# A change to a kernel

A Trainium2 kernel in raw Bass. Each change is traced through the code before it is run; then its result is given, and at the end why.

## The inputs

From the reference program:

~~~python
kernel_name = 'mk_conv_attn_hybrid_d4_conv_nchw384_r4_535f80'
~~~

The reference program's inputs, by name, type and shape:

~~~text
x: float32 [16, 96, 16, 16]
L0_conv_w_qkv: float32 [288, 96]
L0_conv_w_dw: float32 [288, 1, 3, 3]
L0_conv_w_proj: float32 [96, 96]
L0_conv_temperature: float32 [1, 8, 1, 1]
L1_conv_pw_w: float32 [96, 96]
L1_conv_pw_g: float32 [96]
L1_conv_pw_b: float32 [96]
L1_conv_pw_m: float32 [96]
L1_conv_pw_v: float32 [96]
L1_conv_dwk_w: float32 [96, 1, 13, 13]
L1_conv_dwk_g: float32 [96]
L1_conv_dwk_b: float32 [96]
L1_conv_dwk_m: float32 [96]
L1_conv_dwk_v: float32 [96]
L1_conv_dw1_w: float32 [96]
L1_conv_dw1_g: float32 [96]
L1_conv_dw1_b: float32 [96]
L1_conv_dw1_m: float32 [96]
L1_conv_dw1_v: float32 [96]
L2_attn_qkv_w: float32 [288, 96]
L2_attn_proj_w: float32 [96, 96]
L2_attn_proj_b: float32 [96]
L2_attn_temperature: float32 [6, 1, 1]
L2_ffn_gate_w: float32 [96, 4]
L2_ffn_gate_b: float32 [4]
L2_ffn_w1: float32 [4, 96, 384]
L2_ffn_b1: float32 [4, 384]
L2_ffn_w2: float32 [4, 384, 96]
L2_ffn_b2: float32 [4, 96]
L3_attn_w_qkv: float32 [96, 288]
L3_attn_w_proj: float32 [96, 96]
L3_attn_b_proj: float32 [96]
L3_ffn_gate_w: float32 [96, 4]
L3_ffn_gate_b: float32 [4]
L3_ffn_w1: float32 [4, 96, 384]
L3_ffn_b1: float32 [4, 384]
L3_ffn_w2: float32 [4, 384, 96]
L3_ffn_b2: float32 [4, 96]
~~~

## The kernel

This version passes the check below. Parts that the changes do not touch are left out, as marked.

~~~python
from contextlib import ExitStack
import concourse.bass as bass
from concourse import mybir
F32 = mybir.dt.float32
BF16 = mybir.dt.bfloat16
ALU = mybir.AluOpType
ACT = mybir.ActivationFunctionType
AX = mybir.AxisListType
P = 128
B, C, HH, WW = 16, 96, 16, 16
N = HH * WW
T = B * N
NT = T // P
TPI = N // P
PAIRS = B // 2
GN_CH = 3
CA_H, CA_D = 8, 12
H, D = 6, 16
VD = D + 1
E, HID = 4, 384
# ... lines 21 to 44 left out
class Link:
    def __init__(self, eng, sem, base=0):
        self.eng, self.sem, self.base, self.n = eng, sem, base, 0
    def __call__(self, ins):
        self.n += 1
        ins.then_inc(self.sem, 1)
        self.eng.wait_ge(self.sem, self.base + self.n)
# ... lines 52 to 54 left out
    def sb(name, shape, dt=F32):
        return ctx.enter_context(nc.sbuf_tensor(name, shape, dt))
    m = Names()
    m.ps = ctx.enter_context(nc.psum_tensor("ps", [P, 8, 512], F32))
    m.ident = sb("ident", [P, P])
    m.ident_b = sb("ident_b", [P, P], BF16)
# ... lines 61 to 65 left out
    m.headmask = sb("headmask", [C, H])
    m.before = sb("before", [P, 4, E, E])
# ... lines 68 to 70 left out
    m.tok = sb("tok", [P, NT, C])
    m.chan = sb("chan", [C + 1, T])
    m.mv = sb("mv", [P, NT, 2])
# ... lines 74 to 89 left out
        f.gate = sb(f"gate{l}", [C + 1, E])
        f.w1 = sb(f"w1_{l}", [C, E, HID])
# ... lines 92 to 100 left out
    m.s_const, s_pool, s_vecT, s_vecS, s_rstd = (sem(n) for n in ("constants", "pool_own", "vectors_turned", "vectors_kept", "bn_rstd"))
# ... lines 102 to 176 left out
        def _(pe):
            pe.wait_ge(m.s_const, 1)
            pe.wait_ge(s_vec, 16 * n_vec)
            nc.tensor.transpose(m.ps[0:C, 0, 0:NV], m.vecrows[:, :], m.ident[0:NV, 0:NV]).then_inc(s_vecT, 1)
            pe.wait_ge(s_mat, 16 * 7)
            for k, f in enumerate(m.ffn):
                nc.tensor.transpose(m.ps[:, 1, 16 * k:16 * k + E * HC], f.b1rows[:, :],
                                    m.ident[0:E * HC, 0:E * HC]).then_inc(s_vecT, 1)
            pe.wait_ge(s_fold, 2)
            for k in range(NM):
                nc.tensor.transpose(m.ps[0:C + 1, 2 + k // 5, C * (k % 5):C * (k % 5 + 1)], m.raw[:, k, :],
                                    m.ident[0:C, 0:C]).then_inc(s_wps, 1)
# ... lines 189 to 227 left out
def channel_attention(nc, m, sem):
    s_st, s_gm, s_gdve, s_grs, s_xn = (sem(n) for n in ("gn_means", "gn_psum", "gn_dve", "gn_rstd", "gn_done"))
    s_qkv, s_raw, s_ss = (sem(n) for n in ("ca_qkv", "ca_qkv_kept", "ca_squares"))
    s_tap = [sem(f"ca_tap{t}") for t in range(3)]
    s_rn, s_qk, s_tr, s_trs, s_sc, s_nm, s_ex, s_at, s_ap, s_aps, s_out, s_x1, s_pw, s_rc = (sem(n) for n in (
        "ca_norms", "ca_scaled", "ca_turned", "ca_turned_kept", "ca_scores", "ca_max", "ca_exp", "ca_attn",
        "ca_attnproj", "ca_attnproj_kept", "ca_out", "ca_x1", "ca_pool", "ca_recip"))
    ps = m.ps
    with ExitStack() as ctx:
        def sb(name, shape, dt=F32):
            return ctx.enter_context(nc.sbuf_tensor(name, shape, dt))
        st = sb("gn_stats", [C, B, 6])
        mv = sb("gn_mv", [C, B, 2])
        gm = sb("gn_gm", [C, 4, B])
        xn = sb("gn_x", [C, B, N])
# ... lines 243 to 252 left out
        at = sb("ca_at", [C, 2, 2, C])
        apT = sb("ca_apT", [C, 2, C])
        with nc.Block() as block:
            @block.gpsimd
            def _(pool):
                pool.wait_ge(s_gdve, 5)
                pool.tensor_scalar(gm[:, 3, :], gm[:, 3, :], 1e-5, 0.0, ALU.add, ALU.add).then_inc(s_pw, 1)
                pool.wait_ge(s_pw, 1)
                pool.tensor_tensor(gm[:, 1, :], gm[:, 3, :], m.power[0:C, 0:B], ALU.pow).then_inc(s_grs, 1)
                pool.wait_ge(s_ss, 2 * B)
                pool.tensor_scalar(ss[:, :, :], ss[:, :, :], 1e-24, 1e-24, ALU.max, ALU.max).then_inc(s_pw, 1)
                pool.wait_ge(s_pw, 2)
                pool.tensor_tensor(rn[:, :, :].rearrange("p b t -> p (b t)"), ss[:, :, :].rearrange("p b t -> p (b t)"),
                                   m.power[0:C, 0:2 * B], ALU.pow).then_inc(s_pw, 1)
                pool.wait_ge(s_pw, 3)
                pool.tensor_scalar(rn[:, :, 0], rn[:, :, 0], m.vec[:, V_T0:V_T0 + 1], 1.0, ALU.mult, ALU.mult).then_inc(s_rn, 1)
            @block.tensor
            def _(pe):
# ... lines 271 to 305 left out
            def _(act):
# ... lines 307 to 340 left out
            def _(dve):
# ... lines 342 to 364 left out
                with dve.Fori(0, PAIRS) as i:
                    for u in range(2):
                        dve.wait_ge(s_raw, i * 4 + 2 * u + 2)
                        for n, (dy, dx) in enumerate(taps):
                            y0, y1, x0, x1 = max(0, -dy), HH - max(0, dy), max(0, -dx), WW - max(0, dx)
                            k = 3 * (dy + 1) + dx + 1
                            for t in range(3):
# ... lines 372 to 381 left out
                                ins = nc.vector.scalar_tensor_tensor(
# ... lines 383 to 385 left out
                with dve.Fori(0, PAIRS) as i:
# ... lines 387 to 400 left out
                    for u in range(2):
                        dve.wait_ge(s_out, i * 2 + u + 1 + 1)
                        nc.vector.tensor_tensor(m.x1[0:C, bass.ds((2 * i + u) * N, N)], ps[0:C, 6 + u, 0:N],
                                                m.x[:, bass.ds(2 * i + u, 1), :].rearrange("p b n -> p (b n)"), ALU.add).then_inc(s_x1, 1)
                dve.wait_ge(s_x1, B)
def large_conv(nc, m, sem):
    s_win = [sem(f"cv_windows{k}") for k in range(3)]
    s_zero, s_bias, s_pw, s_pwk, s_ct, s_cin = (sem(n) for n in (
        "cv_zeroed", "cv_bias", "cv_pointwise", "cv_pointwise_kept", "cv_turned", "cv_columns"))
    s_cv, s_gl, s_bt, s_btk, s_cm, s_cmk, s_tm, s_tmk, s_st, s_mv = (sem(n) for n in (
        "cv_conv", "cv_gelu", "cv_back", "cv_back_kept", "cv_chan", "cv_chan_kept", "cv_tok", "cv_tok_kept", "cv_stats", "cv_mv"))
    ps = m.ps
    SLOTS = 3
    with ExitStack() as ctx:
        def sb(name, shape, dt=F32):
            return ctx.enter_context(nc.sbuf_tensor(name, shape, dt))
        win = sb("cv_win", [P, SLOTS, CG, WIN])
        rows = sb("cv_rows", [P, 2, C, WW])
# ... lines 419 to 422 left out
        st = sb("cv_st", [P, NT, 6])
        def load_windows(sp, g, k):
            for c in range(CG):
                sp.dma_start(win[WW * c:WW * (c + 1), k, c, :],
                             bass.AP(m.lines_d.tensor, g * (CG * LINE) + c * LINE, [[KW, WW], [1, WIN]])).then_inc(s_win[k], 16)
        with nc.Block() as block:
            @block.sync
            def _(sp):
                for c in range(CG):
                    sp.dma_start(cb[WW * c:WW * (c + 1), :], bass.AP(m.bias_d.tensor, c, [[0, WW], [CG, G]]),
                                 allow_slow_non_contiguous=True).then_inc(s_bias, 16)
                sp.wait_ge(s_zero, 1)
                for k in range(SLOTS):
                    load_windows(sp, k, k)
                with sp.Fori(1, G // SLOTS) as i:
                    for k in range(SLOTS):
                        sp.wait_ge(s_cv, i * SLOTS + (k + 1 - SLOTS))
                        load_windows(sp, i * SLOTS + k, k)
            @block.gpsimd
            def _(pool):
                pool.memset(win[:, :, :, :], 0.0).then_inc(s_zero, 1)
            @block.tensor
            def _(pe):
# ... lines 446 to 450 left out
                for g in range(G):
# ... lines 452 to 455 left out
                    for h in range(2):
                        k = 2 * (g % 2) + h
                        nc.tensor.transpose(ps[:, g // 2 % 4, P * k:P * (k + 1)],
                                            rows[:, h, CG * g:CG * (g + 1), :].rearrange("p c x -> p (c x)"),
                                            m.ident[:, :]).then_inc(s_ct, 1)
                pe.wait_ge(s_cin, G // 2)
                with pe.Fori(0, G // SLOTS) as i:
                    for k in range(SLOTS):
# ... lines 464 to 466 left out
                        for n, j in enumerate(order):
                            y0, y1 = max(0, R - j), HH - max(0, j - R)
                            ins = nc.tensor.matmul(
# ... lines 470 to 473 left out
                        ins.then_inc(s_cv, 1)
                for g in range(G):
# ... lines 476 to 478 left out
                    for h in range(2):
                        k = 2 * h + g % 2
                        nc.tensor.transpose(ps[:, g // 2 % 4, P * k:P * (k + 1)], gl[:, g, h, :], m.ident[:, :]).then_inc(s_bt, 1)
                pe.wait_ge(s_btk, G // 2)
                for h in range(2):
                    for x in range(WW):
                        nc.tensor.transpose(ps[0:C, 4 * h + x // 4, P * (x % 4):P * (x % 4 + 1)], back[:, h, WW - 1 - x, :],
                                            m.ident[:, :]).then_inc(s_cm, 1)
                pe.wait_ge(s_cmk, 8)
                for t in range(NT):
                    nc.tensor.transpose(ps[:, t // 4, C * (t % 4):C * (t % 4 + 1)], m.chan[0:C, P * t:P * (t + 1)],
                                        m.ident[0:C, 0:C]).then_inc(s_tm, 1)
            @block.scalar
            def _(act):
                for s in (s_gl,):
                    act.sem_inc(s, 1)
                nc.scalar.preload_act_table(ACT.Gelu)
                for q in range(0, 8, 2):
                    act.wait_ge(s_pw, 4 * (q + 1))
                    nc.scalar.copy(rows[:, q // 4, :, 4 * (q % 4):4 * (q % 4 + 1)].rearrange("p c x -> p x c"),
                                   ps[:, q, 0:4 * C].rearrange("p (x c) -> p x c", c=C)).then_inc(s_pwk, 1)
                act.wait_ge(s_bias, 16 * CG)
                with act.Fori(0, G // SLOTS) as i:
                    for k in range(SLOTS):
                        act.wait_ge(s_cv, i * SLOTS + k + 1)
                        nc.scalar.activation(gl[:, bass.ds(i * SLOTS + k, 1), :, :].rearrange("p g h n -> p (g h n)"),
                                             ps[:, 4 + k, 0:B * HH], ACT.Gelu,
                                             bias=cb[:, bass.ds(i * SLOTS + k, 1)]).then_inc(s_gl, 1)
                for q in range(0, 8, 2):
                    act.wait_ge(s_cm, 4 * (q + 1))
                    nc.scalar.copy(m.chan[0:C, :].rearrange("c (h n x) -> c h x n", h=2, x=WW)[:, q // 4, 4 * (q % 4):4 * (q % 4 + 1), :],
                                   ps[0:C, q, :].rearrange("p (x n) -> p x n", x=4)).then_inc(s_cmk, 1)
                for q in range(0, 8, 2):
                    act.wait_ge(s_tm, 4 * (q + 1))
                    nc.scalar.copy(m.tok[:, 4 * q:4 * (q + 1), :].rearrange("p t c -> p (t c)"), ps[:, q, 0:4 * C]).then_inc(s_tmk, 1)
            @block.vector
            def _(dve):
# ... lines 516 to 522 left out
                for q in range(G // 2):
                    dve.wait_ge(s_bt, 4 * (q + 1))
                    for h in range(2):
                        ins = nc.vector.tensor_copy(
                            back[:, h, :, 2 * CG * q:2 * CG * (q + 1)].rearrange("p x c -> p c x"),
                            ps[:, q % 4, 2 * P * h:2 * P * (h + 1)].rearrange("p (c x) -> p c x", x=WW))
                    ins.then_inc(s_btk, 1)
                for q in range(1, 8, 2):
                    dve.wait_ge(s_cm, 4 * (q + 1))
                    nc.vector.tensor_copy(m.chan[0:C, :].rearrange("c (h n x) -> c h x n", h=2, x=WW)[:, q // 4, 4 * (q % 4):4 * (q % 4 + 1), :],
                                          ps[0:C, q, :].rearrange("p (x n) -> p x n", x=4)).then_inc(s_cmk, 1)
                for q in range(1, 8, 2):
                    dve.wait_ge(s_tm, 4 * (q + 1))
                    nc.vector.tensor_copy(m.tok[:, 4 * q:4 * (q + 1), :].rearrange("p t c -> p (t c)"), ps[:, q, 0:4 * C]).then_inc(s_tmk, 1)
                dve.wait_ge(s_tmk, 8)
                for t in range(NT):
                    nc.vector.bn_stats(st[:, t, :], m.tok[:, t, :]).then_inc(s_st, 1)
                dve.wait_ge(s_st, NT)
# ... lines 541 to 548 stand in the diff
    link(pool.tensor_tensor(v[:, 1, :], v[:, 0, :], m.power[:, 0:4], ALU.pow))
    pool.wait_ge(*s_free)
    alone(pool, m)
# ... lines 552 to 604 stand in the diff
                for u in range(2):
# ... lines 606 to 760 stand in the diff
        def sb(name, shape, dt=F32):
            return ctx.enter_context(nc.sbuf_tensor(f"ff{layer}_b_{name}", shape, dt))
        xn = sb("xn", [P, 4, C])
        v2 = sb("v2", [P, 2, 4])
        gs = sb("gs", [E, 2, Q])
        sc = sb("sc", [P, NT, E])
        pr = sb("pr", [P, NT, E])
# ... lines 768 to 770 left out
        gate = sb("gate", [P, NT, E])
        bias = sb("bias", [P, 2, 4, C])
        h = sb("h", [P, 2, HC, Q])
        st = sb("st", [P, 4, 6])
        mv = sb("mv", [P, 4, 2])
        fin = sb("fin", [P, 4, C])
        fT = sb("fT", [C, 2, Q])
# ... lines 778 to 793 stand in the diff
                    pool.sem_inc(s_bt, 1)
# ... lines 795 to 802 stand in the diff
                        ins = nc.tensor.transpose(ps[0:C, 0, P * t:P * (t + 1)], xn[:, t, :], m.ident[:, :])
# ... lines 804 to 810 stand in the diff
                    for t in range(4):
                        ins = nc.tensor.transpose(ps[:, 2, E * t:E * (t + 1)], gs[:, 0, P * t:P * (t + 1)], m.ident[0:E, 0:E])
                    ins.then_inc(s_gt, 1)
                def hidden(i, e):
                    for j in range(HC):
                        k = 3 * (e % 2) + j
                        if e >= 2:
# ... lines 818 to 824 stand in the diff
                    if e >= 2:
                        pe.wait_ge(s_ac, i * E + (e - 1) + 1)
                    else:
                        pe.wait_ge(s_ac, i * E + 1)
                    for t in range(4):
                        for j in range(HC):
# ... lines 831 to 842 stand in the diff
                    hidden(i, 2)
                    result(i, 1)
                    hidden(i, 3)
                    result(i, 2)
                    result(i, 3)
                    if last:
                        pe.wait_ge(s_ac, i * E + E + 1)
                        for t in range(4):
                            ins = nc.tensor.transpose(ps[0:C, 0, P * t:P * (t + 1)], fin[:, t, :], m.ident[:, :])
                        ins.then_inc(s_OT, 1)
# ... lines 853 to 868 stand in the diff
                            if j == 0:
                                act.wait_ge(s_Y, i * E + (e - 1) + 1) if e >= 2 else act.wait_ge(s_Y, i * E + 1)
# ... lines 871 to 896 stand in the diff
                own = pr[:, :, :].to_broadcast([P, NT, E, E])
                other = bass.AP(pr[:, :, :].tensor, pr[:, :, :].offset, [pr[:, :, :].ap[0], [E, NT], [0, E], [1, E]])
                before = m.before[:, 0, :, :].rearrange("p a b -> p (a b)")
                link(nc.vector.tensor_tensor(eq[:, :, :, :], other, own, ALU.is_equal))
                link(nc.vector.tensor_tensor(eq[:, :, :, :].rearrange("p t a b -> p t (a b)"), eq[:, :, :, :].rearrange("p t a b -> p t (a b)"),
                                             bass.AP(before.tensor, before.offset, [before.ap[0], [0, NT], [1, E * E]]), ALU.mult))
                link(nc.vector.tensor_tensor(gt[:, :, :, :], other, own, ALU.is_gt))
                link(nc.vector.tensor_tensor(gt[:, :, :, :], gt[:, :, :, :], eq[:, :, :, :], ALU.add))
                link(nc.vector.tensor_reduce(gate[:, :, :], gt[:, :, :, :], AX.X, ALU.add))
                link(nc.vector.scalar_tensor_tensor(gate[:, :, :], gate[:, :, :], 1.5, pr[:, :, :], ALU.is_lt, ALU.mult))
                link(nc.vector.tensor_reduce(one[:, 0, :], gate[:, :, :], AX.X, ALU.add))
                link(nc.vector.tensor_scalar(one[:, 1, :], one[:, 0, :], 1e-9, None, ALU.add))
# ... lines 909 to 940 stand in the diff
        token_attention(nc, m, sem, 2, [m.wT[0:C, M_QKV2 + t, :] for t in range(3)], m.wT[:, M_PROJ2, :])
        experts(nc, m, sem, 2, m.ffn[0])
        token_attention(nc, m, sem, 3, [m.qkv3[:, C * t:C * (t + 1)] for t in range(3)], m.proj3[:, :])
        experts(nc, m, sem, 3, m.ffn[1], out)
def kernel(**inputs):
    import numpy as np
    import concourse.bacc as bacc
# ... lines 948 to 950 left out
    for name in INS:
        arrays[f"in_{name}"] = np.ascontiguousarray(inputs[name])
        a[name] = nc.dram_tensor(f"in_{name}", arrays[f"in_{name}"].shape, F32, kind="ExternalInput").ap()
    out = nc.dram_tensor("out", (B, C, HH, WW), F32, kind="ExternalOutput").ap()
    program(nc, a, out)
    return run_bass_kernel_spmd(nc, [arrays], core_ids=[0]).results[0]["out"]
~~~

## The check

Each version is built for the chip and then run in the instruction-level simulator with its race detector on. The run must end, and the outputs must be finite and agree with the reference within bounds. A version can fail by a data race, a semaphore race, a deadlock, NaN or inf, wrong values, a read of memory that it has not written, or a refusal by the build. The simulator fills memory that was never written with NaN and refuses most reads of bytes that still belong to an earlier tile.

## Change 1, to the kernel above

~~~diff
--- before.py
+++ after.py
@@ -541,8 +541,8 @@
                 for t in range(NT):
                     nc.vector.bn_aggr(m.mv[:, t, :], st[:, t, :]).then_inc(s_mv, 1)
                 dve.wait_ge(s_mv, NT)
-def layer_norm(nc, m, pool, i, xn, v, s_own, s_xn, s_free):
-    link = Link(pool, s_own, i * 3)
+def layer_norm(nc, m, pool, n, i, xn, v, s_own, s_xn, s_free):
+    link = Link(pool, s_own, n * 3)
     mean, var = m.mv[:, bass.ds(4 * i, 4), 0], m.mv[:, bass.ds(4 * i, 4), 1]
     alone(pool, m)
     link(pool.tensor_tensor(v[:, 0, :], var, m.eps[:, :], ALU.add))
@@ -552,53 +552,83 @@
     link(pool.tensor_tensor(xn[:, :, :], m.tok[:, bass.ds(4 * i, 4), :], mean.to_broadcast([P, 4, C]), ALU.subtract))
     alone(pool, m)
     pool.tensor_tensor(xn[:, :, :], xn[:, :, :], v[:, 1, :].to_broadcast([P, 4, C]), ALU.mult).then_inc(s_xn, 1)
-def statistics(nc, m, dve, i, st, mv, s_st, s_mv):
+def statistics(nc, m, dve, n, i, st, mv, s_st, s_mv):
     alone(dve, m)
     for t in range(4):
         nc.vector.bn_stats(st[:, t, :], m.tok[:, bass.ds(4 * i + t, 1), :].rearrange("p t c -> p (t c)")).then_inc(s_st, 1)
-    dve.wait_ge(s_st, i * 8 + 4)
+    dve.wait_ge(s_st, n * 8 + 4)
     alone(dve, m)
     for t in range(4):
         nc.vector.bn_aggr(mv[:, t, :], st[:, t, :]).then_inc(s_st, 1)
-    dve.wait_ge(s_st, i * 8 + 8)
+    dve.wait_ge(s_st, n * 8 + 8)
     nc.vector.tensor_copy(m.mv[:, bass.ds(4 * i, 4), :], mv[:, :, :]).then_inc(s_mv, 1)
 def token_attention(nc, m, sem, layer, w, proj):
-    (s_own, s_xn, s_T, s_xT, s_qk, s_qc, s_v, s_vp, s_S, s_mx, s_M, s_mr, s_ST, s_ex, s_O, s_rc, s_on, s_OT, s_oT, s_pr, s_tk,
-     s_st, s_mv, s_c) = (sem(f"at{layer}_{n}") for n in (
-         "pool_own", "normed", "normed_turned", "xT", "qk", "qk_kept", "v", "v_kept", "scores", "max", "max_turned", "max_rows",
-         "scoresT", "exp", "out", "recip", "out_normed", "out_turned", "outT", "proj", "tok", "stats", "mv", "constants"))
+    (s_own, s_xn, s_T, s_xT, s_qk, s_p1, s_r1, s_p2, s_p3, s_v, s_vp, s_S, s_mx, s_mp, s_M, s_mr, s_ST, s_ex, s_O, s_rc,
+     s_on, s_OT, s_oT, s_pr, s_tk, s_st, s_mv, s_c, s_part, s_stack) = (sem(f"at_{n}") for n in (
+         "pool_own", "normed", "normed_turned", "xT", "qk", "part1", "rest1", "part2", "part3", "v", "v_kept", "scores",
+         "max", "max_parts", "max_turned", "max_rows", "scoresT", "exp", "out", "recip", "out_normed", "out_turned", "outT",
+         "proj", "tok", "stats", "mv", "constants", "parts_stored", "stacks"))
+    s_own_dve = sem("at_dve_own")
     causal = layer == 3
+    first = PAIRS if causal else 0
+    end = first + PAIRS
     mask, maskT = (m.later_b, m.earlier_b) if causal else (m.diag_b, m.diag_b)
     ps = m.ps
-    A, BB = 0, 3
-    CM = C + H
+    MR = 3 * H
+    KR = C + MR
     OW = H * VD
+    W = 2 * N
+    CONSTANTS = 12
     with ExitStack() as ctx:
         def sb(name, shape, dt=F32):
             return ctx.enter_context(nc.sbuf_tensor(f"at{layer}_b_{name}", shape, dt))
         xn = sb("xn", [P, 4, C])
         v2 = sb("v2", [P, 2, 4])
         xT = sb("xT", [C, 2, N])
-        qa = sb("qa", [CM, 2, N])
-        km = sb("km", [CM, 2, H, N])
+        part = sb("part", [C, 3, 2, 2, N], BF16)
+        rest = sb("rest", [C, 2, 2, N])
+        qs = sb("qs", [KR, H, 2, N], BF16)
+        ks = sb("ks", [KR, H, 2, N], BF16)
         vp = sb("vp", [P, 2, TPI, H, OW])
-        mxp = sb("mxp", [P, 2, TPI, CM])
+        mf = sb("mf", [P, 2, 2, TPI, H])
+        mxp = sb("mxp", [P, 2, TPI, KR], BF16)
         pT = sb("pT", [P, 2, TPI, H, N])
         rec = sb("rec", [P, 2, TPI, H])
         on = sb("on", [P, 2, TPI, C])
         oT = sb("oT", [C + 1, 2, N])
         st = sb("st", [P, 4, 6])
         mv = sb("mv", [P, 4, 2])
+        parts_d = nc.dram_tensor(f"at{layer}_parts", [2, H, 3, D, PAIRS, W], BF16, kind="Internal").ap()
         def heads(k):
             return ps[:, k:k + 3, :].rearrange("p k n -> p (k n)").rearrange("p (h n) -> p h n", h=H)
+        def turned_max(u):
+            return ps[0:KR, 6 + u, 0:P].bitcast(BF16)
         with nc.Block() as block:
+            @block.sync
+            def _(sp):
+                def stacks(i):
+                    for k, s in enumerate((s_p1, s_p2, s_p3)):
+                        sp.wait_ge(s, 2 * i + 2)
+                        for t in range(2):
+                            sp.dma_start(parts_d[t, :, 2 - k if t else k, :, bass.ds(i - first, 1), :].rearrange("h d i n -> h d (i n)"),
+                                         part[:, k, t, :, :].rearrange("c u n -> c (u n)")).then_inc(s_part, 16)
+                    sp.wait_ge(s_part, 96 * i + 96)
+                    for row, count in ((0, 3), (3, 2), (5, 1)):
+                        for t, stack in enumerate((qs, ks)):
+                            start = 3 - count if t else 0
+                            sp.dma_start(stack[D * row:D * (row + count), :, :, :].rearrange("r h u n -> r h (u n)"),
+                                         parts_d[t, :, start:start + count, :, bass.ds(i - first, 1), :].rearrange(
+                                             "h k d i n -> (k d) h (i n)")).then_inc(s_stack, 16)
+                stacks(first)
+                with sp.Fori(first + 1, end) as i:
+                    stacks(i)
             @block.gpsimd
             def _(pool):
-                link = Link(pool, s_c)
-                link(pool.memset(km[C:CM, :, :, :], 1.0))
-                for u in range(2):
-                    link(pool.affine_select(out=km[C:CM, u, :, :], in_=km[C:CM, u, :, :], compare_op=ALU.is_equal, fill=0.0,
-                                            base=0, pattern=[[-1, H], [0, N]], channel_multiplier=1))
+                link = Link(pool, s_c, CONSTANTS * causal)
+                link(pool.memset(ks[C:KR, :, :, :], 0.0))
+                for k in range(3):
+                    link(pool.affine_select(out=ks[C:KR, :, :, :], in_=ks[C:KR, :, :, :], compare_op=ALU.not_equal, fill=1.0,
+                                            base=-H * k, pattern=[[-1, H], [0, 2], [0, N]], channel_multiplier=1))
                 link(pool.memset(oT[C:C + 1, :, :], 1.0))
                 link(pool.memset(mxp[:, :, :, :], 0.0))
                 link(pool.memset(vp[:, :, :, :, :], 0.0))
@@ -606,155 +636,226 @@
                     for t in range(TPI):
                         blocks = vp[:, u, t, :, :].rearrange("p h w -> p (h w)")
                         link(pool.memset(bass.AP(blocks.tensor, blocks.offset + D, [blocks.ap[0], [OW + VD, H], [1, 1]]), 1.0))
-                with pool.Fori(0, PAIRS) as i:
-                    layer_norm(nc, m, pool, i, xn, v2, s_own, s_xn, (s_T, i * 2 + 1))
+                pool.sem_inc(s_c, 1)
+                with pool.Fori(first, end) as i:
+                    layer_norm(nc, m, pool, i, i - first, xn, v2, s_own, s_xn, (s_T, i * 2 + 1))
             @block.tensor
             def _(pe):
-                for s in (s_T,):
-                    pe.sem_inc(s, 1)
-                pe.wait_ge(s_c, 10)
-                with pe.Fori(0, PAIRS) as i:
+                if first == 0:
+                    pe.sem_inc(s_T, 1)
+                pe.wait_ge(s_c, CONSTANTS * (1 + causal))
+                def turn(i):
                     pe.wait_ge(s_xn, i + 1)
-                    pe.wait_ge(s_on, i * 2 + 1)
                     for u in range(2):
                         for t in range(TPI):
                             ins = nc.tensor.transpose(ps[0:C, 6 + u, P * t:P * (t + 1)], xn[:, 2 * u + t, :], m.ident[:, :])
                         ins.then_inc(s_T, 1)
-                    pe.wait_ge(s_oT, i * 2 + 1)
-                    pe.wait_ge(s_tk, i * 2 + 1)
-                    for u in range(2):
-                        pe.wait_ge(s_xT, i * 2 + u + 1)
+                def queries_keys(i):
+                    for u in range(2):
+                        pe.wait_ge(s_xT, 2 * i + u + 1)
                         for t in range(2):
                             ins = nc.tensor.matmul(ps[0:C, 3 * u, N * t:N * (t + 1)], w[t], xT[:, u, :], start=True, stop=True)
                         ins.then_inc(s_qk, 1)
+                def values(i):
+                    for u in range(2):
                         for t in range(TPI):
                             ins = nc.tensor.matmul(ps[:, 3 * u + 1, C * t:C * (t + 1)], xT[:, u, P * t:P * (t + 1)], w[2],
                                                    start=True, stop=True)
                         ins.then_inc(s_v, 1)
+                def scores(i):
+                    pe.wait_ge(s_stack, 96 * i + 96)
+                    pe.wait_ge(s_oT, 2 * i + 1)
                     for u in range(2):
                         for t in range(TPI):
                             bank = heads(3 * t)
                             nk = P if causal and t == 0 else N
                             if u == 0:
-                                pe.wait_ge(s_qc, i * 2 + t + 1)
-                                pe.wait_ge(s_vp, i * 2 + t + 1)
+                                pe.wait_ge(s_vp, 2 * i + t + 1)
                             else:
-                                pe.wait_ge(s_qc, i * 2 + 2)
-                                pe.wait_ge(s_mx, i * 4 + t + 1)
+                                pe.wait_ge(s_mx, 4 * i + t + 1)
                             for h in range(H):
-                                nc.tensor.matmul(bank[:, h, 0:nk], qa[0:C, u, P * t:P * (t + 1)], km[0:C, u, h, 0:nk],
+                                nc.tensor.matmul(bank[:, h, 0:nk], qs[0:C, h, u, P * t:P * (t + 1)], ks[0:C, h, u, 0:nk],
                                                  start=True, stop=False)
                                 ins = nc.tensor.matmul(bank[:, h, P * t:P * (t + 1)], m.ident_b[:, :], mask[:, :],
                                                        start=False, stop=True)
                             ins.then_inc(s_S, 1)
-                    for u in range(2):
-                        pe.wait_ge(s_mx, i * 4 + 2 * u + 2)
+                def transposed_scores(i):
+                    for u in range(2):
+                        pe.wait_ge(s_mp, 2 * i + u + 1)
+                        pe.wait_ge(s_tk, 2 * i + 1)
                         for t in range(TPI):
-                            ins = nc.tensor.transpose(ps[0:CM, 6 + u, P * t:P * (t + 1)], mxp[:, u, t, :], m.ident[:, :])
+                            ins = nc.tensor.transpose(turned_max(u)[:, P * t:P * (t + 1)], mxp[:, u, t, :], m.ident_b[:, :])
                         ins.then_inc(s_M, 1)
-                        pe.wait_ge(s_mr, i * 2 + u + 1)
+                        pe.wait_ge(s_mr, 2 * i + u + 1)
                         for t in range(TPI):
                             bank = heads(3 * t)
                             n0 = P if causal and t == 1 else 0
                             if u == 0:
-                                pe.wait_ge(s_mx, i * 4 + t + 3)
+                                pe.wait_ge(s_mx, 4 * i + t + 3)
                             else:
-                                pe.wait_ge(s_ex, i * 4 + t + 1)
+                                pe.wait_ge(s_ex, 4 * i + t + 1)
                             for h in range(H):
-                                nc.tensor.matmul(bank[:, h, n0:N], km[:, u, h, P * t:P * (t + 1)], qa[:, u, n0:N],
+                                nc.tensor.matmul(bank[:, h, n0:N], ks[:, h, u, P * t:P * (t + 1)], qs[:, h, u, n0:N],
                                                  start=True, stop=False)
                                 ins = nc.tensor.matmul(bank[:, h, P * t:P * (t + 1)], m.ident_b[:, :], maskT[:, :],
                                                        start=False, stop=True)
                             ins.then_inc(s_ST, 1)
-                    for u in range(2):
-                        pe.wait_ge(s_ex, i * 4 + 2 * u + 2)
+                def weighted_values(i, u):
+                    pe.wait_ge(s_ex, 4 * i + 2 * u + 2)
+                    for t in range(TPI):
+                        terms = [(k, h) for k in range(1 if causal and t == 0 else TPI) for h in range(H)]
+                        for n, (k, h) in enumerate(terms):
+                            ins = nc.tensor.matmul(ps[:, 6 + u, OW * t:OW * (t + 1)], pT[:, u, k, h, P * t:P * (t + 1)],
+                                                   vp[:, u, k, h, :], start=(n == 0), stop=(n == len(terms) - 1))
+                    ins.then_inc(s_O, 1)
+                def project(i):
+                    for u in range(2):
+                        pe.wait_ge(s_on, 2 * i + u + 1)
                         for t in range(TPI):
-                            terms = [(k, h) for k in range(1 if causal and t == 0 else TPI) for h in range(H)]
-                            for n, (k, h) in enumerate(terms):
-                                ins = nc.tensor.matmul(ps[:, 6 + u, OW * t:OW * (t + 1)], pT[:, u, k, h, P * t:P * (t + 1)],
-                                                       vp[:, u, k, h, :], start=(n == 0), stop=(n == len(terms) - 1))
-                        ins.then_inc(s_O, 1)
-                    for u in range(2):
-                        pe.wait_ge(s_on, i * 2 + u + 1 + 1)
-                        pe.wait_ge(s_ex, i * 4 + 3 + u)
+                            ins = nc.tensor.transpose(ps[0:C, 3 * u + 2, P * t:P * (t + 1)], on[:, u, t, :], m.ident[:, :])
+                        ins.then_inc(s_OT, 1)
+                    for u in range(2):
+                        pe.wait_ge(s_oT, 2 * i + u + 2)
                         for t in range(TPI):
-                            ins = nc.tensor.transpose(ps[0:C, 3 * u, P * t:P * (t + 1)], on[:, u, t, :], m.ident[:, :])
-                        ins.then_inc(s_OT, 1)
-                    for u in range(2):
-                        pe.wait_ge(s_oT, i * 2 + u + 1 + 1)
-                        for t in range(TPI):
-                            ins = nc.tensor.matmul(ps[:, 3 * u + 1, C * t:C * (t + 1)], oT[:, u, P * t:P * (t + 1)], proj,
+                            ins = nc.tensor.matmul(ps[:, 6 + u, C * t:C * (t + 1)], oT[:, u, P * t:P * (t + 1)], proj,
                                                    start=True, stop=True)
                         ins.then_inc(s_pr, 1)
+                turn(first)
+                queries_keys(first)
+                values(first)
+                with pe.Fori(first, end - 1) as i:
+                    scores(i)
+                    transposed_scores(i)
+                    turn(i + 1)
+                    pe.wait_ge(s_ex, 4 * i + 4)
+                    queries_keys(i + 1)
+                    weighted_values(i, 0)
+                    weighted_values(i, 1)
+                    values(i + 1)
+                    project(i)
+                scores(end - 1)
+                transposed_scores(end - 1)
+                weighted_values(end - 1, 0)
+                weighted_values(end - 1, 1)
+                project(end - 1)
             @block.scalar
             def _(act):
-                for s in (s_oT,):
-                    act.sem_inc(s, 1)
                 nc.scalar.preload_act_table(ACT.Exp)
-                with act.Fori(0, PAIRS) as i:
-                    for u in range(2):
-                        act.wait_ge(s_T, i * 2 + u + 1 + 1)
-                        nc.scalar.copy(xT[:, u, :], ps[0:C, 6 + u, 0:N]).then_inc(s_xT, 1)
-                    for u in range(2):
-                        act.wait_ge(s_qk, i * 2 + u + 1)
-                        nc.scalar.copy(qa[0:C, u, :], ps[0:C, 3 * u, 0:N])
-                        for h in range(H):
-                            ins = nc.scalar.activation(km[0:C, u, h, :], ps[0:C, 3 * u, N:2 * N], ACT.Copy,
-                                                       scale=m.headmask[:, h:h + 1])
-                        ins.then_inc(s_qc, 1)
-                    for u in range(2):
-                        act.wait_ge(s_M, i * 2 + u + 1)
-                        nc.scalar.copy(qa[C:CM, u, :], ps[C:CM, 6 + u, 0:N]).then_inc(s_mr, 1)
+                if first == 0:
+                    act.sem_inc(s_oT, 1)
+                def parts(i):
+                    for u in range(2):
+                        act.wait_ge(s_qk, 2 * i + u + 1)
+                        nc.scalar.copy(part[:, 0, :, u, :], ps[0:C, 3 * u, :].rearrange("c (t n) -> c t n", t=2)).then_inc(s_p1, 1)
+                    for u in range(2):
+                        act.wait_ge(s_r1, 2 * i + u + 1)
+                        nc.scalar.copy(part[:, 1, :, u, :], rest[:, u, :, :]).then_inc(s_p2, 1)
+                def weights(i):
+                    for u in range(2):
+                        act.wait_ge(s_M, 2 * i + u + 1)
+                        rows = turned_max(u)[C:KR, :]
+                        nc.scalar.copy(qs[C:KR, :, u, :], bass.AP(rows.tensor, rows.offset, [rows.ap[0], [0, H], [1, N]])).then_inc(s_mr, 1)
                         for t in range(TPI):
                             n0 = P if causal and t == 1 else 0
-                            act.wait_ge(s_ST, i * 4 + 2 * u + t + 1)
+                            act.wait_ge(s_ST, 4 * i + 2 * u + t + 1)
                             nc.scalar.activation(pT[:, u, t, :, n0:N], heads(3 * t)[:, :, n0:N], ACT.Exp).then_inc(s_ex, 1)
-                    for u in range(2):
-                        act.wait_ge(s_OT, i * 2 + u + 1)
-                        nc.scalar.copy(oT[0:C, u, :], ps[0:C, 3 * u, 0:N]).then_inc(s_oT, 1)
+                def out(i):
+                    for u in range(2):
+                        act.wait_ge(s_OT, 2 * i + u + 1)
+                        nc.scalar.copy(oT[0:C, u, :], ps[0:C, 3 * u + 2, 0:N]).then_inc(s_oT, 1)
+                parts(first)
+                with act.Fori(first, end - 1) as i:
+                    weights(i)
+                    parts(i + 1)
+                    out(i)
+                weights(end - 1)
+                out(end - 1)
             @block.vector
             def _(dve):
-                for s in (s_on, s_tk):
-                    dve.sem_inc(s, 1)
-                dve.wait_ge(s_c, 10)
-                with dve.Fori(0, PAIRS) as i:
-                    for u in range(2):
-                        dve.wait_ge(s_v, i * 2 + u + 1)
+                if first == 0:
+                    dve.sem_inc(s_tk, 1)
+                dve.wait_ge(s_c, CONSTANTS * (1 + causal))
+                def normed(i):
+                    for u in range(2):
+                        dve.wait_ge(s_T, 2 * i + u + 2)
+                        nc.vector.tensor_copy(xT[:, u, :], ps[0:C, 6 + u, 0:N]).then_inc(s_xT, 1)
+                def parts(i):
+                    for u in range(2):
+                        dve.wait_ge(s_p1, 2 * i + u + 1)
+                        nc.vector.tensor_tensor(rest[:, u, :, :], ps[0:C, 3 * u, :].rearrange("c (t n) -> c t n", t=2),
+                                                part[:, 0, :, u, :], ALU.subtract).then_inc(s_r1, 1)
+                    for u in range(2):
+                        dve.wait_ge(s_p2, 2 * i + u + 1)
+                        nc.vector.tensor_tensor(part[:, 2, :, u, :], rest[:, u, :, :], part[:, 1, :, u, :],
+                                                ALU.subtract).then_inc(s_p3, 1)
+                def values(i):
+                    for u in range(2):
+                        dve.wait_ge(s_v, 2 * i + u + 1)
                         for t in range(TPI):
                             blocks = vp[:, u, t, :, :].rearrange("p h w -> p (h w)")
                             ins = nc.vector.tensor_copy(
                                 bass.AP(blocks.tensor, blocks.offset, [blocks.ap[0], [OW + VD, H], [1, D]]),
                                 ps[:, 3 * u + 1, C * t:C * (t + 1)].rearrange("p (h d) -> p h d", d=D))
                         ins.then_inc(s_vp, 1)
+                def maxima(i):
                     for u in range(2):
                         for t in range(TPI):
                             nk = P if causal and t == 0 else N
-                            dve.wait_ge(s_S, i * 4 + 2 * u + t + 1)
-                            nc.vector.tensor_reduce(mxp[:, u, t, C:CM], heads(3 * t)[:, :, 0:nk], AX.X, ALU.max,
+                            dve.wait_ge(s_S, 4 * i + 2 * u + t + 1)
+                            nc.vector.tensor_reduce(mf[:, u, 0, t, :], heads(3 * t)[:, :, 0:nk], AX.X, ALU.max,
                                                     negate=True).then_inc(s_mx, 1)
-                    for u in range(2):
-                        dve.wait_ge(s_O, i * 2 + u + 1)
-                        o = ps[:, 6 + u, 0:TPI * OW].rearrange("p (t h w) -> p t h w", t=TPI, h=H)
-                        nc.vector.reciprocal(rec[:, u, :, :], o[:, :, :, D]).then_inc(s_rc, 1)
-                        dve.wait_ge(s_rc, i * 2 + u + 1)
-                        nc.vector.tensor_tensor(on[:, u, :, :].rearrange("p t (h d) -> p t h d", d=D), o[:, :, :, 0:D],
-                                                rec[:, u, :, :].to_broadcast([P, TPI, H, D]), ALU.mult).then_inc(s_on, 1)
-                    for u in range(2):
-                        dve.wait_ge(s_pr, i * 2 + u + 1)
-                        tok = m.tok[:, bass.ds(4 * i + 2 * u, 2), :]
-                        nc.vector.tensor_tensor(tok, ps[:, 3 * u + 1, 0:2 * C].rearrange("p (t c) -> p t c", c=C), tok,
+                        own = 6 * i + 3 * u
+                        dve.wait_ge(s_mx, 4 * i + 2 * u + 2)
+                        nc.vector.tensor_copy(mxp[:, u, :, C:C + H], mf[:, u, 0, :, :]).then_inc(s_own_dve, 1)
+                        dve.wait_ge(s_own_dve, own + 1)
+                        nc.vector.tensor_tensor(mf[:, u, 1, :, :], mf[:, u, 0, :, :], mxp[:, u, :, C:C + H],
+                                                ALU.subtract).then_inc(s_own_dve, 1)
+                        dve.wait_ge(s_own_dve, own + 2)
+                        nc.vector.tensor_copy(mxp[:, u, :, C + H:C + 2 * H], mf[:, u, 1, :, :]).then_inc(s_own_dve, 1)
+                        dve.wait_ge(s_own_dve, own + 3)
+                        nc.vector.tensor_tensor(mxp[:, u, :, C + 2 * H:KR], mf[:, u, 1, :, :], mxp[:, u, :, C + H:C + 2 * H],
+                                                ALU.subtract).then_inc(s_mp, 1)
+                def out(i, u):
+                    dve.wait_ge(s_O, 2 * i + u + 1)
+                    o = ps[:, 6 + u, 0:TPI * OW].rearrange("p (t h w) -> p t h w", t=TPI, h=H)
+                    nc.vector.reciprocal(rec[:, u, :, :], o[:, :, :, D]).then_inc(s_rc, 1)
+                    dve.wait_ge(s_rc, 2 * i + u + 1)
+                    nc.vector.tensor_tensor(on[:, u, :, :].rearrange("p t (h d) -> p t h d", d=D), o[:, :, :, 0:D],
+                                            rec[:, u, :, :].to_broadcast([P, TPI, H, D]), ALU.mult).then_inc(s_on, 1)
+                def add(i):
+                    for u in range(2):
+                        dve.wait_ge(s_pr, 2 * i + u + 1)
+                        tok = m.tok[:, bass.ds(4 * (i - first) + 2 * u, 2), :]
+                        nc.vector.tensor_tensor(tok, ps[:, 6 + u, 0:2 * C].rearrange("p (t c) -> p t c", c=C), tok,
                                                 ALU.add).then_inc(s_tk, 1)
-                    dve.wait_ge(s_tk, i * 2 + 2 + 1)
-                    statistics(nc, m, dve, i, st, mv, s_st, s_mv)
-                dve.wait_ge(s_mv, PAIRS)
+                    dve.wait_ge(s_tk, 2 * i + 3)
+                    statistics(nc, m, dve, i, i - first, st, mv, s_st, s_mv)
+                normed(first)
+                parts(first)
+                values(first)
+                with dve.Fori(first, end - 1) as i:
+                    maxima(i)
+                    normed(i + 1)
+                    parts(i + 1)
+                    out(i, 0)
+                    out(i, 1)
+                    values(i + 1)
+                    add(i)
+                maxima(end - 1)
+                out(end - 1, 0)
+                out(end - 1, 1)
+                add(end - 1)
+                dve.wait_ge(s_mv, end)
 def experts(nc, m, sem, layer, f, out=None):
     (s_own, s_xn, s_T, s_xT, s_g, s_gc, s_gt, s_sc, s_nm, s_ex, s_gd, s_bt, s_F, s_h, s_Y, s_ac, s_st, s_mv, s_OT, s_oc, s_bc) = (
-        sem(f"ff{layer}_{n}") for n in (
+        sem(f"ff_{n}") for n in (
             "pool_own", "normed", "normed_turned", "xT", "gate", "gate_kept", "gate_turned", "gate_scores", "gate_shifted",
             "gate_exp", "gate_dve", "biased", "hidden", "gelu", "result", "added", "stats", "mv", "out_turned", "out_kept",
             "pool_bias"))
-    s_store = [sem(f"ff{layer}_stored{k}") for k in range(2)]
+    s_store = [sem(f"ff_stored{k}") for k in range(2)]
     last = out is not None
+    first = PAIRS if last else 0
+    end = first + PAIRS
     ps = m.ps
     Q = 4 * P
     with ExitStack() as ctx:
@@ -778,16 +879,16 @@
         with nc.Block() as block:
             @block.gpsimd
             def _(pool):
-                with pool.Fori(0, PAIRS) as i:
-                    layer_norm(nc, m, pool, i, xn, v2, s_own, s_xn, (s_T, i + 1))
-                pool.wait_ge(s_gd, GATE_STEPS)
-                with pool.Fori(0, PAIRS) as i:
+                with pool.Fori(first, end) as i:
+                    layer_norm(nc, m, pool, i, i - first, xn, v2, s_own, s_xn, (s_T, i + 1))
+                pool.wait_ge(s_gd, GATE_STEPS * (1 + last))
+                with pool.Fori(first, end) as i:
                     link = Link(pool, s_bc, i * (2 * E))
-                    tok = m.tok[:, bass.ds(4 * i, 4), :]
+                    tok = m.tok[:, bass.ds(4 * (i - first), 4), :]
                     for e in range(E):
                         b2 = f.b2[:, e:e + 1, :]
                         alone(pool, m)
-                        link(pool.tensor_tensor(bias[:, e % 2, :, :], gate[:, bass.ds(4 * i, 4), e].to_broadcast([P, 4, C]),
+                        link(pool.tensor_tensor(bias[:, e % 2, :, :], gate[:, bass.ds(4 * (i - first), 4), e].to_broadcast([P, 4, C]),
                                                 bass.AP(b2.tensor, b2.offset, [b2.ap[0], [0, 4], [1, C]]), ALU.mult))
                         alone(pool, m)
                         link(pool.tensor_tensor(tok, tok, bias[:, e % 2, :, :], ALU.add))
@@ -795,8 +896,9 @@
             @block.tensor
             def _(pe):
                 for s in (s_T, s_gt, s_Y, s_OT):
-                    pe.sem_inc(s, 1)
-                with pe.Fori(0, PAIRS) as i:
+                    if first == 0:
+                        pe.sem_inc(s, 1)
+                with pe.Fori(first, end) as i:
                     pe.wait_ge(s_xn, i + 1)
                     pe.wait_ge(s_xT, i + 1)
                     for t in range(4):
@@ -804,7 +906,7 @@
                     ins.then_inc(s_T, 1)
                     pe.wait_ge(s_xT, i + 1 + 1)
                     pe.wait_ge(s_gc, i + 1)
-                    nc.tensor.matmul(ps[0:E, 1, :], f.gate[:, :], m.chan[:, bass.ds(Q * i, Q)], start=True, stop=True).then_inc(s_g, 1)
+                    nc.tensor.matmul(ps[0:E, 1, :], f.gate[:, :], m.chan[:, bass.ds(Q * (i - first), Q)], start=True, stop=True).then_inc(s_g, 1)
                     pe.wait_ge(s_gc, i + 1 + 1)
                     pe.wait_ge(s_sc, i + 1)
                     alone(pe, m)
@@ -818,7 +920,7 @@
                             pe.wait_ge(s_h, i * (E * HC) + ((e - 2) * HC + j + 1) + 1)
                         elif j == 0:
                             pe.wait_ge(s_h, i * (E * HC) + 1)
-                        nc.tensor.matmul(ps[:, k, :], f.w1[:, e, P * j:P * (j + 1)], m.chan[0:C, bass.ds(Q * i, Q)],
+                        nc.tensor.matmul(ps[:, k, :], f.w1[:, e, P * j:P * (j + 1)], m.chan[0:C, bass.ds(Q * (i - first), Q)],
                                          start=True, stop=True).then_inc(s_F, 1)
                 def result(i, e):
                     pe.wait_ge(s_h, i * (E * HC) + (e + 1) * HC + 1)
@@ -831,12 +933,12 @@
                             ins = nc.tensor.matmul(ps[:, 6 + e % 2, C * t:C * (t + 1)], h[:, e % 2, j, P * t:P * (t + 1)],
                                                    f.w2[:, e * HC + j, :], start=(j == 0), stop=(j == HC - 1))
                     ins.then_inc(s_Y, 1)
-                pe.wait_ge(s_xT, PAIRS + 1)
-                pe.wait_ge(s_gc, PAIRS + 1)
-                pe.wait_ge(s_sc, PAIRS + 1)
-                with pe.Fori(0, PAIRS) as i:
+                pe.wait_ge(s_xT, end + 1)
+                pe.wait_ge(s_gc, end + 1)
+                pe.wait_ge(s_sc, end + 1)
+                with pe.Fori(first, end) as i:
                     if last:
-                        pe.wait_ge(s_oc, i + 1)
+                        pe.wait_ge(s_oc, i - first + 1)
                     hidden(i, 0)
                     hidden(i, 1)
                     result(i, 0)
@@ -853,16 +955,17 @@
             @block.scalar
             def _(act):
                 for s in (s_gc, s_h, s_oc):
-                    act.sem_inc(s, 1)
+                    if first == 0:
+                        act.sem_inc(s, 1)
                 nc.scalar.preload_act_table(ACT.Exp)
-                with act.Fori(0, PAIRS) as i:
+                with act.Fori(first, end) as i:
                     act.wait_ge(s_g, i + 1)
                     act.wait_ge(s_gt, i + 1)
                     nc.scalar.copy(gs[:, 0, :], ps[0:E, 1, :]).then_inc(s_gc, 1)
-                act.wait_ge(s_nm, 1)
+                act.wait_ge(s_nm, 1 + last)
                 nc.scalar.activation(pr[:, :, :], sc[:, :, :], ACT.Exp).then_inc(s_ex, 1)
                 nc.scalar.preload_act_table(ACT.Gelu)
-                with act.Fori(0, PAIRS) as i:
+                with act.Fori(first, end) as i:
                     for e in range(E):
                         for j in range(HC):
                             act.wait_ge(s_F, i * (E * HC) + (e * HC + j + 1))
@@ -871,26 +974,27 @@
                             nc.scalar.activation(h[:, e % 2, j, :], ps[:, 3 * (e % 2) + j, :], ACT.Gelu,
                                                  bias=f.b1[:, e * HC + j:e * HC + j + 1]).then_inc(s_h, 1)
                     if last:
-                        act.wait_ge(s_OT, i + 1 + 1)
+                        act.wait_ge(s_OT, i - first + 2)
                         nc.scalar.copy(fT[:, 0, :], ps[0:C, 0, :]).then_inc(s_oc, 1)
-                        act.wait_ge(s_oc, i + 1 + 1)
-                        act.dma_start(out.rearrange("b c h w -> c b (h w)")[:, bass.ds(2 * i, 2), :],
+                        act.wait_ge(s_oc, i - first + 2)
+                        act.dma_start(out.rearrange("b c h w -> c b (h w)")[:, bass.ds(2 * (i - first), 2), :],
                                       fT[:, 0, :].rearrange("c (b n) -> c b n", n=N)).then_inc(s_store[0], 16)
-                        act.wait_ge(s_store[0], i * 16 + 16)
+                        act.wait_ge(s_store[0], (i - first) * 16 + 16)
             @block.vector
             def _(dve):
                 for s in (s_xT, s_sc, s_ac):
-                    dve.sem_inc(s, 1)
-                with dve.Fori(0, PAIRS) as i:
+                    if first == 0:
+                        dve.sem_inc(s, 1)
+                with dve.Fori(first, end) as i:
                     dve.wait_ge(s_T, i + 1 + 1)
-                    nc.vector.tensor_copy(m.chan[0:C, bass.ds(Q * i, Q)], ps[0:C, 0, :]).then_inc(s_xT, 1)
+                    nc.vector.tensor_copy(m.chan[0:C, bass.ds(Q * (i - first), Q)], ps[0:C, 0, :]).then_inc(s_xT, 1)
                     dve.wait_ge(s_gt, i + 1 + 1)
-                    nc.vector.tensor_copy(sc[:, bass.ds(4 * i, 4), :], ps[:, 2, 0:4 * E].rearrange("p (t e) -> p t e", e=E)).then_inc(s_sc, 1)
-                dve.wait_ge(s_sc, PAIRS + 1)
-                link = Link(dve, s_gd)
+                    nc.vector.tensor_copy(sc[:, bass.ds(4 * (i - first), 4), :], ps[:, 2, 0:4 * E].rearrange("p (t e) -> p t e", e=E)).then_inc(s_sc, 1)
+                dve.wait_ge(s_sc, end + 1)
+                link = Link(dve, s_gd, GATE_STEPS * last)
                 link(nc.vector.tensor_reduce(one[:, 0, :], sc[:, :, :], AX.X, ALU.max))
                 nc.vector.tensor_tensor(sc[:, :, :], sc[:, :, :], one[:, 0, :].to_broadcast([P, NT, E]), ALU.subtract).then_inc(s_nm, 1)
-                dve.wait_ge(s_ex, 1)
+                dve.wait_ge(s_ex, 1 + last)
                 link(nc.vector.tensor_reduce(one[:, 1, :], pr[:, :, :], AX.X, ALU.add))
                 link(nc.vector.reciprocal(one[:, 2, :], one[:, 1, :]))
                 link(nc.vector.tensor_tensor(pr[:, :, :], pr[:, :, :], one[:, 2, :].to_broadcast([P, NT, E]), ALU.mult))
@@ -909,32 +1013,35 @@
                 link(nc.vector.reciprocal(one[:, 2, :], one[:, 1, :]))
                 link(nc.vector.tensor_tensor(gate[:, :, :], gate[:, :, :], one[:, 2, :].to_broadcast([P, NT, E]), ALU.mult))
                 assert link.n == GATE_STEPS
-                with dve.Fori(0, PAIRS) as i:
+                with dve.Fori(first, end) as i:
                     dve.wait_ge(s_bt, i + 1)
                     if last:
-                        dve.wait_ge(s_OT, i + 1)
+                        dve.wait_ge(s_OT, i - first + 1)
                     for e in range(E):
                         dve.wait_ge(s_Y, i * E + (e + 1) + 1)
                         if e:
                             dve.wait_ge(s_ac, i * E + e + 1)
                         for t in range(4):
-                            tok = m.tok[:, bass.ds(4 * i + t, 1), :].rearrange("p t c -> p (t c)")
+                            tok = m.tok[:, bass.ds(4 * (i - first) + t, 1), :].rearrange("p t c -> p (t c)")
                             dst = fin[:, t, :] if last and e == E - 1 else tok
                             ins = nc.vector.scalar_tensor_tensor(
                                 dst, ps[:, 6 + e % 2, C * t:C * (t + 1)],
-                                gate[:, bass.ds(4 * i + t, 1), e], tok, ALU.mult, ALU.add)
+                                gate[:, bass.ds(4 * (i - first) + t, 1), e], tok, ALU.mult, ALU.add)
                         ins.then_inc(s_ac, 1)
                     if not last:
                         dve.wait_ge(s_ac, i * E + E + 1)
-                        statistics(nc, m, dve, i, st, mv, s_st, s_mv)
+                        statistics(nc, m, dve, i, i - first, st, mv, s_st, s_mv)
                 if not last:
-                    dve.wait_ge(s_mv, PAIRS)
+                    dve.wait_ge(s_mv, end)
 GATE_STEPS = 14
 def program(nc, a, out):
     with ExitStack() as ctx:
         m = buffers(nc, ctx)
+        made = {}
         def sem(name):
-            return ctx.enter_context(nc.semaphore(name))
+            if name not in made:
+                made[name] = ctx.enter_context(nc.semaphore(name))
+            return made[name]
         setup(nc, m, a, sem)
         channel_attention(nc, m, sem)
         large_conv(nc, m, sem)
~~~

### Trace

1. Hunks in order.
 - `layer_norm`, `statistics`: a counter `n` is split from the data index `i`. They touch `s_own`, `s_st`, `m.mv`, `m.tok`.
 - `token_attention` semaphores: names `at_*` are shared by layers 2 and 3; `first = PAIRS if causal else 0`.
 - Buffers: `qa`, `km` go; `part`, `rest`, `qs`, `ks`, `mf`, DRAM `parts_d` come; `mxp` becomes BF16.
 - New sync block: stores of `part`, loads of `qs` and `ks`; `s_part`, `s_stack`.
 - Pool: one-hot rows in `ks[C:KR]`, `CONSTANTS` 12.
 - Tensor: software pipeline with turn, queries_keys, values, scores, transposed_scores, weighted_values, project; banks 0-7.
 - Scalar and vector are reordered to match.
 - `experts`: shared `ff_*` names, loops over `first..end`, data index `i - first`.
 - `program`: `sem` caches by name.

2. `layer_norm(nc, m, pool, n, i, ...)` is called as `(nc, m, pool, i, i - first, ...)`. Link base is n*3. Its links are add, pow and subtract: three per trip. At layer 3, i=8, base 24 equals 8 trips of 3. `v` is local. `statistics` uses `n*8+4`; 8 increments per trip, and i=8 gives 68 after 64. In experts layer 3 `statistics` is not called, which leaves no unmet wait, because `if not last` guards `s_mv`.

3. Constants count. Pool links: memset ks 1, affine_select 3, oT 1, mxp 1, vp 1, ones 2*2=4. Total 11, plus `pool.sem_inc(s_c, 1)` = 12. Layer 3: base 12; the links wait 13..23, then 24 = `CONSTANTS * 2`. Is the added `sem_inc` a completion problem? Each link waits for its own completion first, so it follows completed work. Does pool running layer 3 early matter? The Block ends join the engines, as the original layers reused SBUF through the same structure.

4. One-hot rows: C=96, MR=18, KR=114. Partition start 96 with 18 partitions stays inside the last quadrant. Predicate: value = -6k + p - h; where not_equal to 0 the input is kept, else fill 1. For k=0..2 row p=6k+h gets 1. In the contraction, query rows C+6k+h' carry the k-th part of the negative max for head h'. Sum over k for head h is the negative max. The pattern counts are H, 2, N against `ks[C:KR, H, 2, N]`: equal.

5. Stack rows: DMA writes rows D*row..; D=16. (0,3) rows 0-47, (3,2) rows 48-79, (5,1) rows 80-95. Queries, start 0: parts 0,1,2 / 0,1 / 0. Keys, start 3-count: slots 0,1,2 / 1,2 / 2. The key store slot is 2-k: slot 0 is part 2, slot 1 part 1, slot 2 part 0. Pairs: q0·k2, q1·k1, q2·k0; q0·k1, q1·k0; q0·k0. That is the six leading products, a proper split with fp32-like accuracy.

6. Store AP: `parts_d[t, :, slot, :, ds(i-first,1), :]` is h d i n to h d (i n), shape 6,16,512. Source `part[:, k, t]` is [96, 512] by `(u n)`. Do the shapes [6,16,512] and [96,512] match? The element counts are equal at 49152 and the order is the same, partition c=16h+d. Whether `dma_start` insists on equal shapes is a builder matter; the printed `load_windows` has destination [16, WIN] with AP [[KW,WW],[1,WIN]], equal shapes; the passing `act.dma_start(out...)` has equal shapes too. The load: `qs[rows, H, 2, N]` as r h (u n): [48,6,512]; source (k d) h (i n). Can k d merge? Strides: [2,H,3,D,PAIRS,W]: d stride PAIRS*W=4096, k stride D*4096, so k d merges as k=16*d; i is size 1. Shapes equal. Can "h d" on the store merge? h stride is 3*D*4096, so it cannot, which explains leaving it 3-D. Does a DMA carry this? The source is on-chip with dim 0 partitions; DRAM has an arbitrary pattern. The change relies on the DMA balancing unequal shapes; no printed line refuses.

7. Store-then-load order: `s_part` gains 6*16=96 per pair, awaited in full at `96*i+96`. With i=8 in layer 3, 8*96 already stands. Full counts only, so no partial-count issue. Value at the end is 1536. `s_stack` likewise 6*16=96. The waits on `s_part` come when no later DMA is issued, so the count is exact.

8. Overwrite hazards on `qs`, `ks`. Loads for i+1 start after parts(i+1) is complete: `s_p1,s_p2,s_p3 >= 2(i+1)+2`. `s_p1` for i+1 needs `s_qk(i+1)`, which PE issues after transposed_scores(i) and `pe.wait_ge(s_ex, 4*i+4)`. Exp for all tiles means all transposed score matmuls completed. So reads of qs[0:C], ks by PE are done. The race closes through s_ex → PE → s_qk → ACT → s_p1 → SP. The scores(i) reads complete earlier.
 `part` overwrite: ACT parts(i+1) writes `part[:,0]` while stores of pair i read it. Stores of i ended before `s_part >= 96i+96`, before loads, before s_stack, before PE scores(i), before s_qk(i+1). Closed. DVE `part[:,2]` follows s_p2(i+1): closed. `rest`: DVE writes after s_p1(i+1); ACT read of rest(i) came with s_p2(i), DVE waited for it. Its own subtraction read of rest(i) is `s_p3(i)`, awaited by SP before the stacks. Closed.
 `qs[C:KR]` by ACT weights(i): written after s_M(i). PE readers of pair i-1 are done by s_ex(i-1), its own. SP writes rows 0-95 only; distinct rows.

9. PSUM banks. Scores use heads(0) banks 0-2, heads(3) banks 3-5. queries_keys(i+1) writes banks 0 and 3 after s_ex full. values writes banks 1 and 4. project transposes write banks 2, 5. turn(i+1) uses banks 6,7: readers are ACT of turned_max(i) with s_mr, awaited by PE. weighted_values(i,u) writes bank 6+u, while DVE reads xT(i+1) there: PE waited `s_xT 2(i+1)+u+1` in queries_keys(i+1): closed. project's matmul writes bank 6+u after s_oT(2i+u+2), which follows s_OT; PE waited s_on(2i+u+1), so DVE reads of o are finished; both u are awaited in the first loop. transposed_scores(i+1) on 6+u waits `s_tk 2(i+1)+1` = 2i+3: both adds of i. Then scores(i+1) on banks 0-5: bank 0,3 readers are ACT p1 and DVE r1, covered by s_stack. Bank 1,4 by `s_vp 2i+t+1` : t=0 waits first u only, bank 1; t=1 bank 4. Bank 2,5: `s_oT >= 2(i+1)+1` = 2i+3 : counts initial 1 plus 2(i+1). Closed.
 Bank 0 with p1 by ACT and r1 by DVE: r1 waits `s_p1 2i+u+1`, ordered. ACT copying u=1 in bank 3 while DVE reads bank 0: distinct.
 turn(i+1) needs xn(i+1): pool waits s_T `2i+1`, i.e. turn(i-1) done plus 1: 1+2i. Right; at i=8 layer 3, 17 is the standing value.

10. turn(i+1) in the pipeline reads `xn` made from m.tok of pair i+1, and m.mv; add(i) and statistics(i) write pair i. The subtract of pair i+1 in `m.tok` is distinct from add(i). But is pool ahead: xn for pair i+1 overwritten only after s_T. Does pool read m.mv before statistics overwrites m.mv of pair i? Pool reads pair i's before s_xn(i): chained. Across engines the race detector sees byte ranges of dynamic slices; pool at i+2 reads tok 4(i+2).. while DVE writes 4i..: disjoint.

11. Semaphores across layers. s_T at first==0 gets 1; layer 2 ends at 17; layer 3 expects base 2*8+1=17. In attention s_mv: 1 per statistics, `wait_ge(s_mv, end)`: 8, 16. s_on has no seed: waits `2i+u+1`. `s_rc` likewise 1 per u. `s_own_dve` 3 per u, 6 per pair: own=6i+3u. s_mx 4 per pair. Is `s_mp` a completion of all mxp? The last op follows waited ones. Experts: ff s_T layer 2 ends 9, layer 3 begins i=8, wait `i+1`=9. s_bt gets `pool.sem_inc` per trip. s_oc: layer 2 seeds 1 only, never else; layer 3 `i-first+1`=1. s_OT same. s_gt: seed 1 and 8, wait i+1. s_h: seed 1 + 8*12=97; i=8: 96+1. s_nm, s_ex 1+last. s_ac: 4 per pair. GATE_STEPS 14 base.

12. Deadlock order. DVE: maxima(i), normed(i+1), parts(i+1), out, values, add. PE: transposed_scores(i) needs ACT weights; turn; queries_keys waits s_xT; DVE's parts(i+1) waits s_p1; ACT does parts(i+1) after weights(i): fine. values(i+1) on DVE after PE values. project needs s_on; ACT out(i) after. PE scores(i+1) waits s_vp, done before add. PE transposed_scores waits s_tk after add. Closed.
 vp overwrite by values(i+1): DVE after out(i,1), so weighted values complete. xT overwrite by normed(i+1): PE values(i) read xT; s_v(i) was awaited. Rest.

13. mxp read by transpose: writes of i+1 after s_M(i)? DVE maxima(i+1) follows normed(i+1), after s_T, PE in order. `turned_max`: `ps[0:KR,6+u,0:P].bitcast(BF16)` is [114,256], matches BF16 transpose, aligned pairs. ident_b [P,P] BF16 fits. `mf[:,u,0,t,:]` writes from both t; the reuse by i+1 follows s_mp-ordered work: the last subtract reads mf[:,u,1], and the next write waits s_own_dve. DVE copy at i+1 comes after s_xT, itself after PE waited s_mp. Closed.

14. Mixed dtypes: mask BF16 with BF16 qs in one group; fp32 pT with fp32 vp. on-chip space: gone are qa 2048 and km 12288 B; new part 6144, rest 4096, qs 6144, ks 6144, mf 96: growth about 8 KB per partition. Total cannot be formed. `m.headmask` is unused, harmless. The low-precision output of DVE subtract to BF16 is elementwise, not an accumulation.

15. Forecast. Riskiest access is SP's overwrite of `qs`/`ks` for pair i+1, closed by s_qk → ACT → s_p1 → SP, since PE issues `queries_keys(i + 1)` after `transposed_scores(i)`. The remaining doubt is the unequal-shape DMA store and space. A pass is expected.

Verdict before the run: it passes the check (chance of passing: 73 in 100).

### Result

The version passed the check.

## Why change 1 passed

A near version deadlocked:

~~~text
DeadlockException: Deadlock detected!
simulate(): machine quiescent with 11 timeline(s) still parked — deadlock:
  Core 0: PE waits for DVE, DVE waits for PE.
  The program has branches, so an instruction said to be still to come may never run.
  Core 0: PE is stuck at I-2039 (Matmult, kernel.py:687): at_tok (Sem185) is 1 and must be >= 2. DVE I-2539 (TensorTensor, kernel.py:829) would add 1, but comes 19 instructions after I-2503, where DVE is stuck; 7 more instructions would add to it.
[cut]
~~~

From that version to this one:

~~~diff
--- before.py
+++ after.py
@@ -683,5 +683,5 @@
                     for u in range(2):
                         pe.wait_ge(s_mp, 2 * i + u + 1)
-                        pe.wait_ge(s_tk, 2 * i + u + 1)
+                        pe.wait_ge(s_tk, 2 * i + 1)
                         for t in range(TPI):
                             ins = nc.tensor.transpose(turned_max(u)[:, P * t:P * (t + 1)], mxp[:, u, t, :], m.ident_b[:, :])
~~~

The weak place is the reuse of banks 6 and 7. In `transposed_scores(i)` PE writes `turned_max(u)` where `project(i-1)` left the sums that DVE's `add(i-1)` reads. `pe.wait_ge(s_tk, 2 * i + 1)` keeps this right. `s_tk` starts at 1 and each `add` gives 2, so 2i+1 means both adds of every earlier pair are done. It asks nothing of pair i. At i=8 the shared semaphore stands at 1+16=17, which is what is asked.

The near version asked `2 * i + u + 1`. On the first trip with u=1 that is 2, and the missing increment can come only from `add(0)`. DVE reaches `add(0)` after `normed(1)`, `parts(1)`, both `out` calls and `values(1)`. `normed(1)` needs `turn(1)`, which PE issues after `transposed_scores(0)`. The message fits: PE is stuck with at_tok at 1 needing 2, and the DVE TensorTensor that would add 1 comes 19 instructions after the one where DVE is stuck. That DVE stop is likely the `s_T` wait of `normed(1)`; the message does not name it.

The deciding rule comes from the code and the message: on in-order queues a wait may count only increments whose producers do not depend on later work of the waiting engine. The other reuse, SP reloading `qs` and `ks`, is held by s_qk → ACT → s_p1 → SP, since PE issues `queries_keys(i + 1)` after `transposed_scores(i)`.

On a chip. No chip run of this version is shown, and a pass in the simulator leaves that open.

The trace in hindsight. The forecast was right. Step 9 decided it: it read the `s_tk` wait as 2i+3 at trip i+1, covering both adds of pair i. Step 12 closed the cycle question only with "waits s_tk after add", without working u=1 on the first trip.

Step 14 is false in "mf 96": [2, 2, TPI, H] with TPI=2 and H=6 is 48 fp32 values, 192 bytes.

Step 3 rested on a guess about Block ends, step 6 on unseen DMA shape handling, step 14 on a total that could not be formed and on left-out lines for "`m.headmask` is unused". The pass settles that the build accepts the unequal-shape stores and that the space suffices.

To carry over. When a loop is software-pipelined and a buffer-reuse wait is rewritten, work its threshold for each inner index on the first trip, and check that the increments it counts are all issued before any work that depends on the waiting engine going further.
